# A change to a kernel

A Trainium2 kernel in Tile for eight cores. Each change is traced through the code before it is run; then its result is given, and at the end why.

## The inputs

From the reference program:

~~~python
kernel_name = 'mk_prb_d1_jaxref_r4_d8c6cd'
~~~

The reference program's inputs, by name, type and shape, before any split over the cores:

~~~text
L0_attn_x: bfloat16 [8, 1024, 256]
L0_attn_in_proj_w: bfloat16 [1160, 256]
L0_attn_conv_w: bfloat16 [640, 4]
L0_attn_conv_b: bfloat16 [640]
L0_attn_dt_bias: bfloat16 [8]
L0_attn_lambda_base: bfloat16 [8, 32]
L0_attn_theta_base: bfloat16 [8, 32]
L0_attn_theta_w1: bfloat16 [256, 48]
L0_attn_theta_w2: bfloat16 [48, 256]
L0_attn_viscosity_eta: bfloat16 [8, 32]
L0_attn_D: bfloat16 [8]
L0_attn_norm_w: bfloat16 [512]
L0_attn_out_proj_w: bfloat16 [256, 512]
L0_ffn_router_w: bfloat16 [256, 8]
L0_ffn_router_b: bfloat16 [8]
L0_ffn_expert_w: bfloat16 [8, 256, 256]
L0_ffn_expert_b: bfloat16 [8, 256]
~~~

## The kernel

This version passes the check below.

~~~python
from contextlib import ExitStack
import concourse.tile as tile
from concourse import mybir
BF = mybir.dt.bfloat16
F32 = mybir.dt.float32
ACT = mybir.ActivationFunctionType
ALU = mybir.AluOpType
AX = mybir.AxisListType
PI = 3.14159265
TWO_PI = 6.283185
INV_2PI = 1.0 / 6.283185307179586
MAGIC = 12582912.0
LIM = 85.0
CORES = ("core_a", "core_b", "hbm")
def input_shard_spec():
    return {"L0_attn_x": (CORES, None, None)}
def bc(ap, axis, n):
    u = ap.unsqueeze(axis)
    shape = list(u.shape)
    shape[axis] = n
    return u.to_broadcast(shape)
def kernel(tc, ins, outs):
    nc = tc.nc
    out = outs[0]
    V, S, G, T, Y = nc.vector, nc.scalar, nc.gpsimd, nc.tensor, nc.sync
    x_d = ins["L0_attn_x"]
    win_d = ins["L0_attn_in_proj_w"]
    cw_d = ins["L0_attn_conv_w"]
    cb_d = ins["L0_attn_conv_b"]
    with ExitStack() as es:
        cp = es.enter_context(tc.sbuf_pool(name="const", bufs=1))
        wpc = es.enter_context(tc.sbuf_pool(name="workc", bufs=2))
        mp = es.enter_context(tc.sbuf_pool(name="mid", bufs=1))
        xpool = es.enter_context(tc.sbuf_pool(name="xpool", bufs=2))
        es.enter_context(tc.manual_schedule())
        early = ExitStack()
        es.callback(early.close)
        ap_ = early.enter_context(tc.sbuf_pool(name="early", bufs=1))
        wpa = early.enter_context(tc.sbuf_pool(name="worka", bufs=2))
        pp = es.enter_context(tc.psum_pool(name="ps", bufs=8))
        dp = es.enter_context(tc.tile_pool(name="dram", bufs=1, space=tile.bass.MemoryType.DRAM))
        es.enter_context(nc.allow_non_contiguous_dma(reason="small parameter loads"))
        es.enter_context(nc.allow_low_precision(reason="bf16 operands"))
        def C(name, shape, dt=BF):
            return cp.tile(shape, dt, name=name)
        def M(name, shape, dt=BF, tag=None):
            return mp.tile(shape, dt, name=name, tag=tag or name)
        def A(name, shape, dt=BF, tag=None):
            return ap_.tile(shape, dt, name=name, tag=tag or name)
        def ps(shape, dt=F32):
            full = pp.tile([128, 512] if dt == F32 else [128, 1024], dt, name="psb", tag="psb")
            n = 1
            for s in shape[1:]:
                n *= s
            ap = full[: shape[0], :n]
            if len(shape) == 3:
                ap = ap.rearrange("p (a b) -> p a b", a=shape[1])
            elif len(shape) == 4:
                ap = ap.rearrange("p (a b c) -> p a b c", a=shape[1], b=shape[2])
            return ap
        x_sb = C("x_sb", [128, 8, 256])
        xv = x_d[0].rearrange("(n p) d -> p n d", p=128)
        xn = M("xn", [128, 8, 256], tag="xn_dg")
        xT = M("xT", [128, 2, 1024], tag="xin_xT")
        wzxT = M("wzxT", [128, 2, 1024])
        t1a = A("t1a", [49, 1024])
        wbk = A("wbk", [128, 4, 256], tag="wbk_bcs")
        wbT = A("wbT", [128, 2, 4, 128], tag="wbT_wo")
        wzx = A("wzx", [128, 8, 256])
        wdt = A("wdt", [8, 256])
        w1 = A("w1", [128, 2, 48])
        w2a = A("w2a", [49, 256])
        wbc = A("wbc", [128, 256])
        cwall = A("cwall", [128, 5, 4])
        etlb = A("etlb", [128, 2, 2])
        cbbc = A("cbbc", [128, 1])
        dtb = A("dtb", [128, 8])
        rw = A("rw", [128, 2, 8])
        rbb = A("rbb", [128, 8])
        db = A("db", [128, 8])
        cbx = M("cbx", [1, 512])
        nw = A("nw", [128, 4])
        ew = C("ew", [128, 2, 8, 256])
        eb = C("eb", [8, 256])
        ident = C("ident", [128, 128])
        ones = C("ones", [128, 128])
        negh = C("negh", [128, 8], F32)
        mask = C("mask", [128, 128])
        dmat = C("dmat", [128, 2, 2, 2, 128])
        ud = C("ud", [128, 2, 2, 2, 1024])
        S.preload_act_table_set("natural_log_exp_and_others")
        Y.dma_start(x_sb[:, 0:4], xv[:, 0:4])
        S.dma_start(x_sb[:, 4:8], xv[:, 4:8])
        Y.dma_start(wdt[:], win_d[1152:1160])
        S.dma_start(cwall[:], cw_d.rearrange("(c p) k -> p c k", p=128))
        Y.dma_start(wbc[:], win_d[1024:1152])
        Y.dma_start(w1[:], ins["L0_attn_theta_w1"].rearrange("(c p) e -> p c e", p=128))
        S.dma_start(rw[:], ins["L0_ffn_router_w"].rearrange("(c p) e -> p c e", p=128))
        Y.dma_start(w2a[:48], ins["L0_attn_theta_w2"][:, :])
        S.dma_start(w2a[48:49], ins["L0_attn_theta_base"].rearrange("h k -> (h k)").unsqueeze(0))
        S.dma_start(etlb[:, 0], ins["L0_attn_viscosity_eta"].rearrange("(c j) k -> (j k) c", j=4))
        S.dma_start(etlb[:, 1], ins["L0_attn_lambda_base"].rearrange("(c j) k -> (j k) c", j=4))
        Y.dma_start(wzx[:, 4:8], win_d[512:1024].rearrange("(c p) d -> p c d", p=128))
        Y.dma_start(cbx[:], cb_d[0:512].unsqueeze(0))
        Y.dma_start(wzx[:, 0:4], win_d[0:512].rearrange("(c p) d -> p c d", p=128))
        for kk in range(2):
            Y.dma_start(ew[:, kk], ins["L0_ffn_expert_w"][:, kk * 128 : kk * 128 + 128].rearrange("e p d -> p e d"))
        Y.dma_start(eb[:], ins["L0_ffn_expert_b"][:, :])
        Y.dma_start(nw[:], ins["L0_attn_norm_w"].rearrange("(c p) -> p c", p=128))
        G.memset(negh[:], -0.5)
        G.memset(ident[:], 1.0)
        G.affine_select(ident[:], ident[:], [[-1, 128]], ALU.is_equal, 0.0, base=0, channel_multiplier=1)
        G.dma_start(dtb[:], ins["L0_attn_dt_bias"][:].partition_broadcast(128))
        G.dma_start(rbb[:], ins["L0_ffn_router_b"][:].partition_broadcast(128))
        G.dma_start(db[:], ins["L0_attn_D"][:].partition_broadcast(128))
        for g in range(2):
            for r in range(2):
                q = g * 2 + r
                G.dma_start(cbbc[32 * q : 32 * q + 32], cb_d[512 + 64 * g : 576 + 64 * g].rearrange("(k r) -> k r", r=2)[:, r : r + 1])
        udf = ud[:].rearrange("p a b c t -> p (a b c t)")
        V.memset(ones[:], 1.0)
        one8 = A("one8", [128, 8], F32)
        V.memset(one8[:], 1.0)
        lim = A("lim", [128, 128])
        V.memset(lim[:], LIM)
        hpi = A("hpi", [128, 1], F32)
        V.memset(hpi[:], PI / 2)
        wei = A("wei", [128, 8], F32)
        xnT = C("xnT", [128, 2, 1028])
        V.memset(xnT[:, :, 0:4], 0.0)
        V.memset(udf[:, 0:4096].bitcast(F32), 0.0)
        id2 = A("id2", [128, 64])
        sel = A("sel", [128, 64, 32])
        st = A("st", [128, 8, 6], F32)
        mv = A("mv", [128, 8, 2], F32)
        rstd = A("rstd", [128, 8], F32)
        for hf in range(2):
            sl = slice(4 * hf, 4 * hf + 4)
            for n in range(4 * hf, 4 * hf + 4):
                V.bn_stats(st[:, n], x_sb[:, n])
            for n in range(4 * hf, 4 * hf + 4):
                V.bn_aggr(mv[:, n], st[:, n])
            V.tensor_scalar(rstd[:, sl], mv[:, sl, 1], 1e-5, None, ALU.add)
            G.tensor_tensor(rstd[:, sl], rstd[:, sl], negh[:, 0:4], ALU.pow)
            if hf == 0:
                G.iota(wei[:], [[-1, 8]], base=8, channel_multiplier=0, allow_small_or_imprecise_dtypes=True)
        pr = ps([128, 8, 8])
        pdd = ps([128, 8, 8])
        for hf in range(2):
            p0 = ps([128, 2, 512], BF)
            for kk in range(2):
                for n in range(4):
                    T.transpose(p0[:, kk, n * 128 : n * 128 + 128], x_sb[:, 4 * hf + n, kk * 128 : kk * 128 + 128], ident[:])
            S.copy(xT[:, :, 512 * hf : 512 * hf + 512], p0)
            for n in range(4 * hf, 4 * hf + 4):
                V.tensor_scalar(xn[:, n], x_sb[:, n], mv[:, n, 0:1], rstd[:, n : n + 1], ALU.subtract, ALU.mult)
            if hf == 0:
                V.tensor_tensor(id2[:], ident[:, 0:64], ident[:, 64:128], ALU.add)
        def wz_t(i):
            p = ps([128, 2, 512], BF)
            for kk in range(2):
                for c in range(4):
                    T.transpose(p[:, kk, c * 128 : c * 128 + 128], wzx[:, 4 * i + c, kk * 128 : kk * 128 + 128], ident[:])
            S.copy(wzxT[:, :, 512 * i : 512 * i + 512], p)
        wdtT = A("wdtT", [128, 2, 8])
        pw = ps([128, 2, 8], BF)
        for kk in range(2):
            T.transpose(pw[:, kk], wdt[:, kk * 128 : kk * 128 + 128], ident[:8, :8])
        V.tensor_copy(wdtT[:], pw)
        pcs = ps([128, 8])
        for kk in range(2):
            T.matmul(pcs, ones[:], rw[:, kk], start=kk == 0, stop=kk == 1)
        wz_t(1)
        for hf in range(2):
            p1 = ps([128, 2, 512], BF)
            for kk in range(2):
                for n in range(4):
                    T.transpose(p1[:, kk, n * 128 : n * 128 + 128], xn[:, 4 * hf + n, kk * 128 : kk * 128 + 128], ident[:])
            (S.copy if hf else V.tensor_copy)(xnT[:, :, 4 + 512 * hf : 516 + 512 * hf], p1)
            for n in range(4 * hf, 4 * hf + 4):
                for kk in range(2):
                    T.matmul(pr[:, n], xT[:, kk, n * 128 : n * 128 + 128], rw[:, kk], start=kk == 0, stop=kk == 1)
        wz_t(0)
        pt1 = []
        for hf in range(2):
            for n in range(4 * hf, 4 * hf + 4):
                for kk in range(2):
                    T.matmul(pdd[:, n], xnT[:, kk, 4 + n * 128 : 132 + n * 128], wdtT[:, kk], start=kk == 0, stop=kk == 1)
        for hf in range(2):
            p = ps([48, 512])
            for kk in range(2):
                T.matmul(p, w1[:, kk], xnT[:, kk, 4 + 512 * hf : 516 + 512 * hf], start=kk == 0, stop=kk == 1)
            pt1.append(p)
        G.tensor_copy(sel[:], bc(id2[:], 2, 32))
        G.memset(t1a[:], 1.0)
        G.memset(mask[:], 1.0)
        G.affine_select(mask[:], mask[:], [[1, 128]], ALU.is_ge, 0.0, base=0, channel_multiplier=-1)
        da = A("da", [128, 8, 8], F32)
        dab = A("dab", [128, 8, 8], F32)
        dt = A("dt", [128, 8, 8], F32)
        lg = A("lg", [128, 8, 8], F32)
        l2 = A("l2", [128, 8, 8], F32)
        l3 = A("l3", [128, 8, 8], F32)
        lm = A("lm", [128, 8], F32)
        gate = A("gate", [128, 8], F32)
        oh = A("oh", [128, 8, 8])
        cs = A("cs", [128, 8], F32)
        ohT = M("ohT", [8, 1024])
        ohd = dp.tile([8, 8, 128], BF, name="ohd")
        etl = A("etl", [128, 2, 2], F32)
        V.tensor_copy(etl[:], etlb[:])
        nwf = A("nwf", [128, 4], F32)
        V.tensor_copy(nwf[:], nw[:])
        V.tensor_copy(cs[:], pcs)
        V.tensor_tensor(l2[:], bc(cs[:], 1, 8), bc(mv[:, :, 0], 2, 8), ALU.mult)
        for k in range(4):
            V.tensor_scalar(wbk[:, k], wbc[:], cwall[:, 4, k : k + 1], None, ALU.mult)
        V.tensor_tensor(lg[:], pr, l2[:], ALU.subtract)
        V.tensor_tensor(lg[:], lg[:], bc(rstd[:], 2, 8), ALU.mult)
        V.tensor_tensor(da[:], pdd, bc(dtb[:], 1, 8), ALU.add)
        V.scalar_tensor_tensor(dab[:], da[:], -1.0, da[:], ALU.mult, ALU.max)
        V.tensor_tensor(lg[:], lg[:], bc(rbb[:], 1, 8), ALU.add)
        V.tensor_reduce(lm[:], lg[:], AX.X, ALU.max)
        S.activation(dab[:], dab[:], ACT.Exp, scale=-1.0)
        S.activation(dab[:], dab[:], ACT.Ln, bias=one8[:, 0:1])
        V.tensor_tensor(lg[:], lg[:], bc(lm[:], 2, 8), ALU.subtract)
        S.activation(l2[:], lg[:], ACT.Exp)
        S.preload_act_table_set("silu_and_others")
        for hf in range(2):
            S.activation(t1a[:48, 512 * hf : 512 * hf + 512], pt1[hf], ACT.Tanh)
        pwb = ps([128, 2, 4, 128], BF)
        for kk in range(2):
            for k in range(4):
                T.transpose(pwb[:, kk, k], wbk[:, k, kk * 128 : kk * 128 + 128], ident[:])
        V.scalar_tensor_tensor(dt[:], da[:], 0.0, dab[:], ALU.max, ALU.add)
        dhl = A("dhl", [128, 2, 64])
        dtf = dt[:].rearrange("p n h -> p (n h)")
        V.tensor_copy(dhl[:, 0], dtf)
        V.tensor_tensor(dhl[:, 1], dtf, dhl[:, 0], ALU.subtract)
        pdt = ps([128, 128], BF)
        T.transpose(pdt, dhl[:].rearrange("p a b -> p (a b)"), ident[:])
        dtT = A("dtT", [128, 128])
        V.scalar_tensor_tensor(l3[:], lg[:], 0.0, bc(wei[:], 1, 8), ALU.is_ge, ALU.mult)
        V.tensor_copy(dtT[:], pdt)
        V.tensor_reduce(lm[:], l3[:], AX.X, ALU.max)
        V.tensor_reduce(gate[:], l2[:], AX.X, ALU.add)
        V.tensor_tensor(l3[:], l3[:], bc(lm[:], 2, 8), ALU.is_equal)
        V.reciprocal(gate[:], gate[:])
        V.tensor_tensor(oh[:], l3[:], bc(gate[:], 2, 8), ALU.mult)
        def router2():
            poh = ps([8, 1024], BF)
            for n in range(8):
                T.transpose(poh[:, n * 128 : n * 128 + 128], oh[:, n], ident[:])
            V.tensor_copy(ohT[:], poh)
            Y.dma_start(ohd[:].rearrange("n e t -> e n t"), ohT[:].rearrange("e (n t) -> e n t", n=8))
        eu = M("eu", [128, 2, 1024])
        ev = M("ev", [128, 2, 1024])
        co = M("co", [128, 2, 1024])
        si = M("si", [128, 2, 1024])
        ldt = M("ldt", [128, 2, 1024], F32)
        plast = A("plast", [128, 2], F32)
        FD = C("FD", [128, 2, 8], F32)
        class Th:
            pass
        def theta_pe(hf):
            ths = [Th(), Th()]
            sl = slice(512 * hf, 512 * hf + 512)
            for h in range(2):
                th = ths[h]
                q = ps([128, 4, 128])
                for n in range(4):
                    i = 8 * (4 * hf + n) + 4 * h
                    T.matmul(q[:, n], sel[:, i : i + 4].rearrange("p j k -> p (j k)"), dtT[:], start=True, stop=True)
                th.q = q.rearrange("p n t -> p (n t)")
                th.p = ps([128, 512])
                T.matmul(th.p, w2a[:, h * 128 : h * 128 + 128], t1a[:, sl], start=True, stop=True)
            return ths
        def theta_a(hf, ths):
            sl = slice(512 * hf, 512 * hf + 512)
            for h in range(2):
                th = ths[h]
                th.dtr = mp.tile([128, 512], F32, name="dtr", tag="dtr", bufs=4)
                th.thc = wpa.tile([128, 512], F32, name="thc", tag="thc", bufs=3)
                th.thd = wpa.tile([128, 512], F32, name="thd", tag="thd", bufs=3)
                th.ph = th.thc
                S.copy(th.dtr[:], th.q)
                V.tensor_scalar(th.thc[:], th.p, PI / 2, -PI / 2, ALU.min, ALU.max)
                S.activation(ldt[:, h, sl], th.thc[:], ACT.Square)
                G.tensor_scalar(ldt[:, h, sl], ldt[:, h, sl], etl[:, 0, h : h + 1], etl[:, 1, h : h + 1], ALU.mult, ALU.add)
                G.tensor_tensor(ldt[:, h, sl], ldt[:, h, sl], th.dtr[:], ALU.mult)
                V.scalar_tensor_tensor(th.thd[:], th.thc[:], INV_2PI, th.q, ALU.mult, ALU.mult)
            for h in range(2):
                th = ths[h]
                init = 0.0 if hf == 0 else plast[:, h : h + 1]
                V.tensor_tensor_scan(th.ph[:], bc(one8[:, 0], 1, 512), th.thd[:], init, ALU.mult, ALU.add)
                if hf == 0:
                    V.tensor_copy(plast[:, h : h + 1], th.ph[:, 511:512])
                V.tensor_scalar(th.thd[:], th.ph[:], MAGIC, MAGIC, ALU.add, ALU.subtract)
                G.tensor_tensor(th.ph[:], th.ph[:], th.thd[:], ALU.subtract)
            for h in range(2):
                for n in range(4):
                    tl = slice(512 * hf + 128 * n, 512 * hf + 128 * n + 128)
                    V.tensor_tensor_scan(ldt[:, h, tl], ldt[:, h, tl], lim[:], 0.0, ALU.add, ALU.min)
            return ths
        def theta_sin(hf, ths):
            sl = slice(512 * hf, 512 * hf + 512)
            for h in range(2):
                th = ths[h]
                S.activation(si[:, h, sl], th.ph[:], ACT.Sin, scale=TWO_PI)
                S.activation(th.thd[:], th.ph[:], ACT.Abs)
                S.activation(co[:, h, sl], th.thd[:], ACT.Sin, scale=-TWO_PI, bias=hpi[:])
        def theta_exp(hf, ths):
            sl = slice(512 * hf, 512 * hf + 512)
            S.activation(eu[:, :, sl], ldt[:, :, sl], ACT.Exp, scale=-1.0)
            S.activation(ev[:, :, sl], ldt[:, :, sl], ACT.Exp)
            a, b = (1, 5) if hf == 0 else (5, 8)
            S.activation(FD[:, :, a:b], ldt[:].rearrange("p h (n t) -> p h n t", t=128)[:, :, a - 1 : b - 1, 127], ACT.Exp, scale=-1.0)
            for h in range(2):
                G.tensor_tensor(ev[:, h, sl], ev[:, h, sl], ths[h].dtr[:], ALU.mult)
        bcs = A("bcs", [128, 1024], tag="wbk_bcs")
        bcd = dp.tile([2, 4, 32, 512], BF, name="bcd")
        rep = M("rep", [128, 4, 1024])
        def bcproj(hf):
            sl = slice(512 * hf, 512 * hf + 512)
            p = ps([128, 512])
            for i, (k, kk) in enumerate([(k, kk) for k in range(4) for kk in range(2)]):
                T.matmul(p, wbT[:, kk, k], xnT[:, kk, 1 + k + 512 * hf : 513 + k + 512 * hf], start=i == 0, stop=i == 7)
            S.activation(bcs[:, sl], p, ACT.Silu, bias=cbbc[:])
            Y.dma_start(bcd[hf].rearrange("q k t -> (q k) t"), bcs[:, sl])
            for j in range(4):
                Y.dma_start(rep[32 * j : 32 * j + 32, :, sl], bcd[hf].rearrange("q k t -> k q t"))
        vv = C("vv", [128, 2, 2, 1024])
        uu = C("uu", [128, 2, 2, 1024])
        def uv(hf, g):
            sl = slice(512 * hf, 512 * hf + 512)
            def W(nm):
                return mp.tile([128, 2, 512], BF, name=nm, tag=nm, bufs=1)
            def rp(q):
                return bc(rep[:, q, sl], 1, 2)
            e, tr = (ev, "es") if g else (eu, "es")
            es_ = W(tr)
            ec = e[:, :, sl]
            V.tensor_tensor(es_[:], ec, si[:, :, sl], ALU.mult)
            yield
            V.tensor_tensor(ec, ec, co[:, :, sl], ALU.mult)
            yield
            es_ = es_[:]
            Br, Bi, Cr, Ci = rp(0), rp(1), rp(2), rp(3)
            if g == 0:
                todo = ((uu[:, 0], Cr, ec, Ci, es_, ALU.subtract), (uu[:, 1], Cr, es_, Ci, ec, ALU.add))
            else:
                todo = ((vv[:, 0], Br, ec, Bi, es_, ALU.add), (vv[:, 1], Br, es_, Bi, ec, ALU.subtract))
            for dst, a, b, c, d, op in todo:
                ta, tb = W("ta"), W("tb")
                V.tensor_tensor(ta[:], b, a, ALU.mult)
                yield
                V.tensor_tensor(tb[:], d, c, ALU.mult)
                yield
                V.tensor_tensor(dst[:, :, sl], ta[:], tb[:], op)
                yield
            if g == 0:
                for j in range(4):
                    Y.dma_start(ud[32 * j : 32 * j + 32, :, :, j % 2, sl].rearrange("p a b t -> p (a b) t"), uu[32 * j : 32 * j + 32, :, :, sl].rearrange("p a b t -> p (a b) t"))
        zs = C("zs", [128, 4, 1024])
        xs = C("xs", [128, 8, 512])
        def proj(i, hf, c):
            p = ps([128, 512])
            for kk in range(2):
                T.matmul(p, wzxT[:, kk, i * 512 + c * 128 : i * 512 + c * 128 + 128], xnT[:, kk, 4 + 512 * hf : 516 + 512 * hf], start=kk == 0, stop=kk == 1)
            return p
        def xproj(hf):
            for c in range(4):
                S.copy(xin[:, c, 4 + 512 * hf : 516 + 512 * hf], proj(1, hf, c))
        def zproj(hf, cs_=range(4)):
            for c in cs_:
                S.activation(zs[:, c, 512 * hf : 512 * hf + 512], proj(0, hf, c), ACT.Silu)
        def conv(n):
            p = ps([128, 512])
            T.matmul(p, ones[0:1, :], cbx[:], start=True, stop=False, skip_group_check=True)
            for c in range(4):
                for k in range(4):
                    T.matmul(p[:, c * 128 : c * 128 + 128], xin[:, c, 1 + k + n * 128 : 129 + k + n * 128], dg[:, c, k], start=False, stop=c == 3 and k == 3, skip_group_check=True)
            S.activation(xs[:, n], p, ACT.Silu)
        t0 = C("t0", [128, 8, 256], F32)
        ohbs = {}
        def ohb_load(m):
            o = xpool.tile([128, 2, 8, 128], BF, name="ohb", tag="ohb")
            Y.dma_start(o[:].rearrange("p n e t -> p (n e t)"), ohd[2 * m : 2 * m + 2].rearrange("n e t -> (n e t)").partition_broadcast(128))
            ohbs[2 * m], ohbs[2 * m + 1] = o[:, 0], o[:, 1]
        def moe_xe(n, E):
            xe = xpool.tile([128, 2, 8, 128], BF, name="xe", tag="xe")
            for kk in range(2):
                E.tensor_tensor(xe[:, kk], bc(xnT[:, kk, 4 + n * 128 : 132 + n * 128], 1, 8), ohbs[n], ALU.mult)
            return xe
        def moe_mm(n, xe):
            pm = ps([128, 256])
            T.matmul(pm, ident[:], x_sb[:, n], start=True, stop=False)
            T.matmul(pm, ohT[:, n * 128 : n * 128 + 128], eb[:], start=False, stop=False)
            for e in range(8):
                for kk in range(2):
                    T.matmul(pm, xe[:, kk, e], ew[:, kk, e], start=False, stop=e == 7 and kk == 1)
            S.copy(t0[:, n], pm)
        woT = C("woT", [128, 4, 256])
        dg = M("dg", [128, 4, 4, 128], tag="xn_dg")
        xin = M("xin", [128, 4, 1028], tag="xin_xT")
        G.memset(xin[:, :, 0:4], 0.0)
        G.tensor_tensor(dg[:].rearrange("p c k t -> p (c k) t"), bc(ident[:], 1, 16), bc(cwall[:, 0:4].rearrange("p c k -> p (c k)"), 2, 128), ALU.mult)
        Sbd = []
        for i in range(2):
            sb = C("Sbd%d" % i, [128, 2, 2, 128])
            G.memset(sb[:].rearrange("p a b c -> p (a b c)").bitcast(F32), 0.0)
            Sbd.append(sb)
        G.memset(udf[:, 4096:8192].bitcast(F32), 0.0)
        for kk in range(2):
            S.copy(
                wbT[:, kk].rearrange("p t (g r k) -> p (t g) r k", g=2, r=2),
                pwb[:, kk].rearrange("p t (g k r) -> p (t g) r k", g=2, r=2),
            )
        th0 = theta_pe(0)
        theta_a(0, th0)
        router2()
        bcproj(0)
        th1 = theta_pe(1)
        for j in range(2):
            for h in range(2):
                G.tensor_tensor(dmat[:, j, h], bc(ident[:], 1, 2), bc(db[:, 4 * h + 2 * j : 4 * h + 2 * j + 2], 2, 128), ALU.mult)
        ohb_load(0)
        ohb_load(1)
        theta_sin(0, th0)
        theta_a(1, th1)
        theta_exp(0, th0)
        xproj(0)
        xproj(1)
        S.preload_act_table_set("silu_and_others")
        bcproj(1)
        wo = A("wo", [128, 2, 512], tag="wbT_wo")
        Y.dma_start(wo[:], ins["L0_attn_out_proj_w"].rearrange("(c p) e -> p c e", p=128))
        for _ in uv(0, 0):
            pass
        xes = {}
        xes[0] = moe_xe(0, G)
        conv(0)
        conv(1)
        theta_sin(1, th1)
        conv(2)
        conv(3)
        zproj(0)
        xes[1] = moe_xe(1, G)
        ohb_load(2)
        moe_mm(0, xes[0])
        theta_exp(1, th1)
        S.preload_act_table_set("silu_and_others")
        conv(4)
        for _ in uv(0, 1):
            pass
        p = ps([128, 4, 256], BF)
        for c in range(4):
            for dd in range(2):
                T.transpose(p[:, c, dd * 128 : dd * 128 + 128], wo[:, dd, c * 128 : c * 128 + 128], ident[:])
        for c in range(4):
            S.activation(woT[:, c], p[:, c], ACT.Copy, scale=nwf[:, c : c + 1])
        def uv1():
            for g in range(2):
                yield from uv(1, g)
        filler = uv1()
        def fill(k):
            for _ in range(k):
                next(filler, None)
        early.close()
        lp = es.enter_context(tc.sbuf_pool(name="late", bufs=1, reuse_waits="tile"))
        S32 = C("S32", [128, 2, 2, 64], F32)
        every = lp.tile([128, 8, 8, 256], BF, name="every")
        mine = C("mine", [128, 8, 256])
        wp = wpc
        def m_mm(n):
            tsl = slice(n * 128, n * 128 + 128)
            pj = [ps([128, 2, 256]) for _ in range(2)]
            for j in range(2):
                T.matmul(pj[j].rearrange("p a b -> p (a b)"), ident[:], dmat[:, j].rearrange("p h a t -> p (h a t)"), start=True, stop=False, skip_group_check=True)
            for h in range(2):
                for ri in range(2):
                    for j in range(2):
                        rs = slice(64 * j, 64 * j + 64)
                        T.matmul(pj[j][:, h], vv[rs, ri, h, tsl], ud[rs, ri, h, :, tsl], start=False, stop=h == 1 and ri == 1, tile_position=(64 * j, 0), skip_group_check=True)
            return pj
        def m_ev(pj):
            ms = wp.tile([128, 8, 128], BF, name="ms", tag="ms")
            for j in range(2):
                V.tensor_tensor(ms[:, 4 * j : 4 * j + 4], pj[j].rearrange("p h (a t) -> p (h a) t", a=2), bc(mask[:], 1, 4), ALU.mult)
            return ms
        def y_mm(n, ms):
            tsl = slice(n * 128, n * 128 + 128)
            py = [ps([128, 2, 128]) for _ in range(2)]
            for j in range(2):
                for h in range(2):
                    for i in range(2):
                        hd = 4 * h + 2 * j + i
                        T.matmul(py[j][64 * i : 64 * i + 64, h], xs[:, n, hd * 64 : hd * 64 + 64], ms[:, 4 * j + 2 * h + i], start=h == 0, stop=n == 0 and h == 1, skip_group_check=True)
            if n:
                for h in range(2):
                    for ri in range(2):
                        for j in range(2):
                            rs = slice(64 * j, 64 * j + 64)
                            T.matmul(py[j][:, h], Sbd[n % 2][rs, ri, h], uu[rs, ri, h, tsl], start=False, stop=h == 1 and ri == 1, tile_position=(64 * j, 0), skip_group_check=True)
            return py
        def v_t(n):
            tsl = slice(n * 128, n * 128 + 128)
            pv = ps([128, 4, 128], BF)
            for ri in range(2):
                for h in range(2):
                    T.transpose(pv[:, ri * 2 + h], vv[:, ri, h, tsl], ident[:])
            vT = wp.tile([128, 4, 128], BF, name="vT", tag="vT")
            S.copy(vT[:], pv)
            return vT
        def s_mm(n, vT):
            pd = ps([128, 2, 2, 64])
            for ri in range(2):
                for h in range(2):
                    for j in range(4):
                        hd = 4 * h + j
                        T.matmul(pd[32 * j : 32 * j + 32, ri, h], vT[:, ri * 2 + h, 32 * j : 32 * j + 32], xs[:, n, hd * 64 : hd * 64 + 64], start=True, stop=True, tile_position=(0, 32 * j))
            return pd
        def s_up(n, pd):
            if n == 0:
                V.tensor_copy(S32[:], pd)
            else:
                for h in range(2):
                    V.scalar_tensor_tensor(S32[:, :, h], S32[:, :, h], FD[:, h, n : n + 1], pd[:, :, h], ALU.mult, ALU.add)
            Fb = bc(bc(FD[:, :, n + 1], 1, 2), 3, 64)
            Sb = wp.tile([128, 2, 2, 64], BF, name="Sb", tag="Sb")
            G.tensor_tensor(Sb[:], S32[:], Fb, ALU.mult)
            for j in range(4):
                d = Sbd[(n + 1) % 2][32 * j : 32 * j + 32, :, :, 64 * (j % 2) : 64 * (j % 2) + 64]
                if j < 2:
                    G.tensor_copy(d, Sb[32 * j : 32 * j + 32])
                else:
                    S.copy(d, Sb[32 * j : 32 * j + 32])
        def g_ev(n, py):
            tsl = slice(n * 128, n * 128 + 128)
            g = wp.tile([128, 4, 128], BF, name="g", tag="g")
            for j in range(2):
                V.tensor_tensor(g[:, j::2], py[j], zs[:, j::2, tsl], ALU.mult)
            g2 = wp.tile([128, 4, 128], BF, name="g2", tag="g2", bufs=1)
            S.activation(g2[:], g[:], ACT.Square)
            return g, g2
        def o_mm(g, g2):
            po = ps([128, 257])
            for c in range(4):
                T.matmul(po[:, 256:257], g2[:, c], ones[:, 0:1], start=c == 0, stop=c == 3)
            for c in range(4):
                T.matmul(po[:, 0:256], g[:, c], woT[:, c], start=c == 0, stop=c == 3)
            return po
        def rg_(po):
            rg = wp.tile([128, 1], F32, name="rg", tag="rg")
            V.tensor_scalar(rg[:], po[:, 256:257], 1.0 / 512, 1e-5, ALU.mult, ALU.add)
            G.tensor_tensor(rg[:], rg[:], negh[:, 0:1], ALU.pow)
            return rg
        vT = v_t(0)
        pj = m_mm(0)
        pd = s_mm(0, vT)
        ms = m_ev(pj)
        xes[2] = moe_xe(2, G)
        fill(4)
        pend = None
        with tc.collective(replica_groups=[list(range(8))], shared_outs=[every[:]], sems=8) as cc:
            def finish(n, po, rg):
                V.scalar_tensor_tensor(mine[:, n], po[:, 0:256], rg[:], t0[:, n], ALU.mult, ALU.add)
                inc = cc.remote_dma_broadcast_einops(every[:, n], mine[:, n], remote_sem=cc.sems[n], repeat="R p f -> S p R f")
                cc.wait_inc(cc.sems[n], inc, acquire=[every[:, n]])
            def store(n):
                Y.dma_start(out[:, n * 128 : n * 128 + 128].rearrange("r p d -> p r d"), every[:, n])
            extra = {0: ("m1",), 1: ("c5", "m2"), 2: ("z0", "c6", "m3"), 3: ("z1", "c7", "m4"), 4: ("m5",), 5: ("m6",), 6: ("m7",)}
            fills = {0: 4, 1: 4, 2: 4}
            for n in range(8):
                if n < 7:
                    s_up(n, pd)
                if n < 6:
                    vT = v_t(n + 1)
                if pend:
                    po = o_mm(*pend)
                    rg = rg_(po)
                py = y_mm(n, ms)
                if n < 7:
                    pj = m_mm(n + 1)
                g, g2 = g_ev(n, py)
                if n < 6:
                    pd = s_mm(n + 1, vT)
                for t in extra.get(n, ()):
                    k = int(t[1])
                    if t[0] == "m":
                        moe_mm(k, xes[k])
                        if k == 1:
                            xes[3] = moe_xe(3, G)
                            ohb_load(3)
                    elif t[0] == "c":
                        conv(k)
                    else:
                        zproj(1, (2 * k, 2 * k + 1))
                if n < 7:
                    ms = m_ev(pj)
                if pend:
                    finish(n - 1, po, rg)
                if n > 1:
                    store(n - 2)
                pend = (g, g2)
                fill(fills.get(n, 0))
                if 0 < n < 5:
                    xes[n + 3] = moe_xe(n + 3, V)
            po = o_mm(*pend)
            rg = rg_(po)
            finish(7, po, rg)
            store(6)
            store(7)
~~~

## The check

Each version is built for the chip and then run in the instruction-level simulator with its race detector on. The run must end, and the outputs must be finite and agree with the reference within bounds. A version can fail by a data race, a semaphore race, a deadlock, NaN or inf, wrong values, a read of memory that it has not written, or a refusal by the build. The simulator fills memory that was never written with NaN and refuses most reads of bytes that still belong to an earlier tile. Tile gives a tile its slot at its first write; tiles of one tag take their slots in the order in which the code first writes them, while other ready work may be reordered; a deadlock over slots is found when the kernel is built.

## Change 1, to the kernel above

~~~diff
--- before.py
+++ after.py
@@ -11,6 +11,7 @@
 INV_2PI = 1.0 / 6.283185307179586
 MAGIC = 12582912.0
 LIM = 85.0
+OHB = 4
 CORES = ("core_a", "core_b", "hbm")
 def input_shard_spec():
     return {"L0_attn_x": (CORES, None, None)}
@@ -87,7 +88,6 @@
         negh = C("negh", [128, 8], F32)
         mask = C("mask", [128, 128])
         dmat = C("dmat", [128, 2, 2, 2, 128])
-        ud = C("ud", [128, 2, 2, 2, 1024])
         S.preload_act_table_set("natural_log_exp_and_others")
         Y.dma_start(x_sb[:, 0:4], xv[:, 0:4])
         S.dma_start(x_sb[:, 4:8], xv[:, 4:8])
@@ -102,11 +102,13 @@
         S.dma_start(etlb[:, 1], ins["L0_attn_lambda_base"].rearrange("(c j) k -> (j k) c", j=4))
         Y.dma_start(wzx[:, 4:8], win_d[512:1024].rearrange("(c p) d -> p c d", p=128))
         Y.dma_start(cbx[:], cb_d[0:512].unsqueeze(0))
+        wo = A("wo", [128, 2, 512])
+        Y.dma_start(nw[:], ins["L0_attn_norm_w"].rearrange("(c p) -> p c", p=128))
+        Y.dma_start(wo[:], ins["L0_attn_out_proj_w"].rearrange("(c p) e -> p c e", p=128))
         Y.dma_start(wzx[:, 0:4], win_d[0:512].rearrange("(c p) d -> p c d", p=128))
         for kk in range(2):
             Y.dma_start(ew[:, kk], ins["L0_ffn_expert_w"][:, kk * 128 : kk * 128 + 128].rearrange("e p d -> p e d"))
         Y.dma_start(eb[:], ins["L0_ffn_expert_b"][:, :])
-        Y.dma_start(nw[:], ins["L0_attn_norm_w"].rearrange("(c p) -> p c", p=128))
         G.memset(negh[:], -0.5)
         G.memset(ident[:], 1.0)
         G.affine_select(ident[:], ident[:], [[-1, 128]], ALU.is_equal, 0.0, base=0, channel_multiplier=1)
@@ -117,7 +119,6 @@
             for r in range(2):
                 q = g * 2 + r
                 G.dma_start(cbbc[32 * q : 32 * q + 32], cb_d[512 + 64 * g : 576 + 64 * g].rearrange("(k r) -> k r", r=2)[:, r : r + 1])
-        udf = ud[:].rearrange("p a b c t -> p (a b c t)")
         V.memset(ones[:], 1.0)
         one8 = A("one8", [128, 8], F32)
         V.memset(one8[:], 1.0)
@@ -128,7 +129,6 @@
         wei = A("wei", [128, 8], F32)
         xnT = C("xnT", [128, 2, 1028])
         V.memset(xnT[:, :, 0:4], 0.0)
-        V.memset(udf[:, 0:4096].bitcast(F32), 0.0)
         id2 = A("id2", [128, 64])
         sel = A("sel", [128, 64, 32])
         st = A("st", [128, 8, 6], F32)
@@ -210,7 +210,6 @@
         etl = A("etl", [128, 2, 2], F32)
         V.tensor_copy(etl[:], etlb[:])
         nwf = A("nwf", [128, 4], F32)
-        V.tensor_copy(nwf[:], nw[:])
         V.tensor_copy(cs[:], pcs)
         V.tensor_tensor(l2[:], bc(cs[:], 1, 8), bc(mv[:, :, 0], 2, 8), ALU.mult)
         for k in range(4):
@@ -247,6 +246,7 @@
         V.tensor_tensor(l3[:], l3[:], bc(lm[:], 2, 8), ALU.is_equal)
         V.reciprocal(gate[:], gate[:])
         V.tensor_tensor(oh[:], l3[:], bc(gate[:], 2, 8), ALU.mult)
+        V.tensor_copy(nwf[:], nw[:])
         def router2():
             poh = ps([8, 1024], BF)
             for n in range(8):
@@ -358,9 +358,6 @@
                 yield
                 V.tensor_tensor(dst[:, :, sl], ta[:], tb[:], op)
                 yield
-            if g == 0:
-                for j in range(4):
-                    Y.dma_start(ud[32 * j : 32 * j + 32, :, :, j % 2, sl].rearrange("p a b t -> p (a b) t"), uu[32 * j : 32 * j + 32, :, :, sl].rearrange("p a b t -> p (a b) t"))
         zs = C("zs", [128, 4, 1024])
         xs = C("xs", [128, 8, 512])
         def proj(i, hf, c):
@@ -384,15 +381,16 @@
         t0 = C("t0", [128, 8, 256], F32)
         ohbs = {}
         def ohb_load(m):
-            o = xpool.tile([128, 2, 8, 128], BF, name="ohb", tag="ohb")
+            o = xpool.tile([128, 2, 8, 128], BF, name="ohb", tag="ohb", bufs=3)
             Y.dma_start(o[:].rearrange("p n e t -> p (n e t)"), ohd[2 * m : 2 * m + 2].rearrange("n e t -> (n e t)").partition_broadcast(128))
             ohbs[2 * m], ohbs[2 * m + 1] = o[:, 0], o[:, 1]
-        def moe_xe(n, E):
-            xe = xpool.tile([128, 2, 8, 128], BF, name="xe", tag="xe")
-            for kk in range(2):
-                E.tensor_tensor(xe[:, kk], bc(xnT[:, kk, 4 + n * 128 : 132 + n * 128], 1, 8), ohbs[n], ALU.mult)
-            return xe
-        def moe_mm(n, xe):
+        xes = {}
+        def moe_xe(n, kk, E):
+            if kk == 0:
+                xes[n] = xpool.tile([128, 2, 8, 128], BF, name="xe", tag="xe", bufs=3)
+            E.tensor_tensor(xes[n][:, kk], bc(xnT[:, kk, 4 + n * 128 : 132 + n * 128], 1, 8), ohbs[n], ALU.mult)
+        def moe_mm(n):
+            xe = xes[n]
             pm = ps([128, 256])
             T.matmul(pm, ident[:], x_sb[:, n], start=True, stop=False)
             T.matmul(pm, ohT[:, n * 128 : n * 128 + 128], eb[:], start=False, stop=False)
@@ -410,7 +408,6 @@
             sb = C("Sbd%d" % i, [128, 2, 2, 128])
             G.memset(sb[:].rearrange("p a b c -> p (a b c)").bitcast(F32), 0.0)
             Sbd.append(sb)
-        G.memset(udf[:, 4096:8192].bitcast(F32), 0.0)
         for kk in range(2):
             S.copy(
                 wbT[:, kk].rearrange("p t (g r k) -> p (t g) r k", g=2, r=2),
@@ -419,46 +416,42 @@
         th0 = theta_pe(0)
         theta_a(0, th0)
         router2()
-        bcproj(0)
-        th1 = theta_pe(1)
-        for j in range(2):
-            for h in range(2):
-                G.tensor_tensor(dmat[:, j, h], bc(ident[:], 1, 2), bc(db[:, 4 * h + 2 * j : 4 * h + 2 * j + 2], 2, 128), ALU.mult)
-        ohb_load(0)
-        ohb_load(1)
-        theta_sin(0, th0)
-        theta_a(1, th1)
-        theta_exp(0, th0)
-        xproj(0)
-        xproj(1)
-        S.preload_act_table_set("silu_and_others")
-        bcproj(1)
-        wo = A("wo", [128, 2, 512], tag="wbT_wo")
-        Y.dma_start(wo[:], ins["L0_attn_out_proj_w"].rearrange("(c p) e -> p c e", p=128))
-        for _ in uv(0, 0):
-            pass
-        xes = {}
-        xes[0] = moe_xe(0, G)
-        conv(0)
-        conv(1)
-        theta_sin(1, th1)
-        conv(2)
-        conv(3)
-        zproj(0)
-        xes[1] = moe_xe(1, G)
-        ohb_load(2)
-        moe_mm(0, xes[0])
-        theta_exp(1, th1)
-        S.preload_act_table_set("silu_and_others")
-        conv(4)
-        for _ in uv(0, 1):
-            pass
         p = ps([128, 4, 256], BF)
         for c in range(4):
             for dd in range(2):
                 T.transpose(p[:, c, dd * 128 : dd * 128 + 128], wo[:, dd, c * 128 : c * 128 + 128], ident[:])
         for c in range(4):
             S.activation(woT[:, c], p[:, c], ACT.Copy, scale=nwf[:, c : c + 1])
+        bcproj(0)
+        th1 = theta_pe(1)
+        dbv = db[:].rearrange("p (h j b) -> p b j h", h=2, j=2)
+        for b in range(2):
+            for jj in range(2):
+                G.tensor_tensor(dmat[:, b, jj], bc(ident[:], 1, 2), bc(dbv[:, b, jj], 2, 128), ALU.mult)
+        for m in range(3):
+            ohb_load(m)
+        theta_sin(0, th0)
+        theta_a(1, th1)
+        xproj(0)
+        xproj(1)
+        theta_exp(0, th0)
+        theta_exp(1, th1)
+        S.preload_act_table_set("silu_and_others")
+        for k in range(3):
+            for kk in range(2):
+                moe_xe(k, kk, G)
+        bcproj(1)
+        for _ in uv(0, 0):
+            pass
+        for k in range(4):
+            conv(k)
+        theta_sin(1, th1)
+        zproj(0)
+        for k in range(4, 8):
+            conv(k)
+        moe_mm(0)
+        for _ in uv(0, 1):
+            pass
         def uv1():
             for g in range(2):
                 yield from uv(1, g)
@@ -472,21 +465,32 @@
         every = lp.tile([128, 8, 8, 256], BF, name="every")
         mine = C("mine", [128, 8, 256])
         wp = wpc
-        def m_mm(n):
+        def m_half(n, pj, jj):
             tsl = slice(n * 128, n * 128 + 128)
-            pj = [ps([128, 2, 256]) for _ in range(2)]
-            for j in range(2):
-                T.matmul(pj[j].rearrange("p a b -> p (a b)"), ident[:], dmat[:, j].rearrange("p h a t -> p (h a t)"), start=True, stop=False, skip_group_check=True)
+            for b in range(2):
+                T.matmul(pj[b], ident[:], dmat[:, b, jj], start=jj == 0 or n == 7, stop=False, skip_group_check=True)
             for h in range(2):
                 for ri in range(2):
-                    for j in range(2):
-                        rs = slice(64 * j, 64 * j + 64)
-                        T.matmul(pj[j][:, h], vv[rs, ri, h, tsl], ud[rs, ri, h, :, tsl], start=False, stop=h == 1 and ri == 1, tile_position=(64 * j, 0), skip_group_check=True)
+                    for b in range(2):
+                        r0 = 32 * (2 * jj + b)
+                        rs = slice(r0, r0 + 32)
+                        T.matmul(pj[b][:, h], vv[rs, ri, h, tsl], uu[rs, ri, h, tsl], start=False, stop=(jj == 1 or n == 7) and h == 1 and ri == 1, tile_position=(r0, 0), skip_group_check=True)
+        def m_a(n):
+            pj = [ps([128, 4, 128]) for _ in range(4 if n == 7 else 2)]
+            m_half(n, [p[:, 0:2] for p in pj[:2]], 0)
+            return n, pj
+        def m_b(a):
+            n, pj = a
+            m_half(n, [p[:, 0:2] for p in pj[2:]] if n == 7 else [p[:, 2:4] for p in pj], 1)
             return pj
         def m_ev(pj):
-            ms = wp.tile([128, 8, 128], BF, name="ms", tag="ms")
-            for j in range(2):
-                V.tensor_tensor(ms[:, 4 * j : 4 * j + 4], pj[j].rearrange("p h (a t) -> p (h a) t", a=2), bc(mask[:], 1, 4), ALU.mult)
+            ms = wp.tile([128, 2, 4, 128], BF, name="ms", tag="ms")
+            for b in range(2):
+                if len(pj) == 4:
+                    for jj in range(2):
+                        V.tensor_tensor(ms[:, b, 2 * jj : 2 * jj + 2], pj[2 * jj + b][:, 0:2], bc(mask[:], 1, 2), ALU.mult)
+                else:
+                    V.tensor_tensor(ms[:, b], pj[b], bc(mask[:], 1, 4), ALU.mult)
             return ms
         def y_mm(n, ms):
             tsl = slice(n * 128, n * 128 + 128)
@@ -495,7 +499,7 @@
                 for h in range(2):
                     for i in range(2):
                         hd = 4 * h + 2 * j + i
-                        T.matmul(py[j][64 * i : 64 * i + 64, h], xs[:, n, hd * 64 : hd * 64 + 64], ms[:, 4 * j + 2 * h + i], start=h == 0, stop=n == 0 and h == 1, skip_group_check=True)
+                        T.matmul(py[j][64 * i : 64 * i + 64, h], xs[:, n, hd * 64 : hd * 64 + 64], ms[:, i, 2 * j + h], start=h == 0, stop=n == 0 and h == 1, skip_group_check=True)
             if n:
                 for h in range(2):
                     for ri in range(2):
@@ -526,21 +530,16 @@
             else:
                 for h in range(2):
                     V.scalar_tensor_tensor(S32[:, :, h], S32[:, :, h], FD[:, h, n : n + 1], pd[:, :, h], ALU.mult, ALU.add)
-            Fb = bc(bc(FD[:, :, n + 1], 1, 2), 3, 64)
-            Sb = wp.tile([128, 2, 2, 64], BF, name="Sb", tag="Sb")
-            G.tensor_tensor(Sb[:], S32[:], Fb, ALU.mult)
             for j in range(4):
-                d = Sbd[(n + 1) % 2][32 * j : 32 * j + 32, :, :, 64 * (j % 2) : 64 * (j % 2) + 64]
-                if j < 2:
-                    G.tensor_copy(d, Sb[32 * j : 32 * j + 32])
-                else:
-                    S.copy(d, Sb[32 * j : 32 * j + 32])
+                rs = slice(32 * j, 32 * j + 32)
+                d = Sbd[(n + 1) % 2][rs, :, :, 64 * (j % 2) : 64 * (j % 2) + 64]
+                G.tensor_tensor(d, S32[rs], bc(bc(FD[rs, :, n + 1], 1, 2), 3, 64), ALU.mult)
         def g_ev(n, py):
             tsl = slice(n * 128, n * 128 + 128)
             g = wp.tile([128, 4, 128], BF, name="g", tag="g")
             for j in range(2):
                 V.tensor_tensor(g[:, j::2], py[j], zs[:, j::2, tsl], ALU.mult)
-            g2 = wp.tile([128, 4, 128], BF, name="g2", tag="g2", bufs=1)
+            g2 = wp.tile([128, 4, 128], BF, name="g2", tag="g2")
             S.activation(g2[:], g[:], ACT.Square)
             return g, g2
         def o_mm(g, g2):
@@ -555,13 +554,16 @@
             V.tensor_scalar(rg[:], po[:, 256:257], 1.0 / 512, 1e-5, ALU.mult, ALU.add)
             G.tensor_tensor(rg[:], rg[:], negh[:, 0:1], ALU.pow)
             return rg
+        fill(2)
+        ma = m_a(0)
         vT = v_t(0)
-        pj = m_mm(0)
         pd = s_mm(0, vT)
+        pj = m_b(ma)
         ms = m_ev(pj)
-        xes[2] = moe_xe(2, G)
-        fill(4)
+        s_up(0, pd)
+        fill(2)
         pend = None
+        ohb_load(3)
         with tc.collective(replica_groups=[list(range(8))], shared_outs=[every[:]], sems=8) as cc:
             def finish(n, po, rg):
                 V.scalar_tensor_tensor(mine[:, n], po[:, 0:256], rg[:], t0[:, n], ALU.mult, ALU.add)
@@ -569,43 +571,38 @@
                 cc.wait_inc(cc.sems[n], inc, acquire=[every[:, n]])
             def store(n):
                 Y.dma_start(out[:, n * 128 : n * 128 + 128].rearrange("r p d -> p r d"), every[:, n])
-            extra = {0: ("m1",), 1: ("c5", "m2"), 2: ("z0", "c6", "m3"), 3: ("z1", "c7", "m4"), 4: ("m5",), 5: ("m6",), 6: ("m7",)}
+            xe_g = {0: ((3, 0),), 1: ((3, 1),), 2: ((4, 0),), 3: ((5, 0),), 4: ((6, 0),), 5: ((7, 0),)}
+            xe_v = {2: ((4, 1),), 3: ((5, 1),), 4: ((6, 1),), 5: ((7, 1),)}
             fills = {0: 4, 1: 4, 2: 4}
             for n in range(8):
                 if n < 7:
-                    s_up(n, pd)
+                    ma = m_a(n + 1)
                 if n < 6:
                     vT = v_t(n + 1)
+                py = y_mm(n, ms)
                 if pend:
                     po = o_mm(*pend)
                     rg = rg_(po)
-                py = y_mm(n, ms)
-                if n < 7:
-                    pj = m_mm(n + 1)
                 g, g2 = g_ev(n, py)
                 if n < 6:
                     pd = s_mm(n + 1, vT)
-                for t in extra.get(n, ()):
-                    k = int(t[1])
-                    if t[0] == "m":
-                        moe_mm(k, xes[k])
-                        if k == 1:
-                            xes[3] = moe_xe(3, G)
-                            ohb_load(3)
-                    elif t[0] == "c":
-                        conv(k)
-                    else:
-                        zproj(1, (2 * k, 2 * k + 1))
+                    s_up(n + 1, pd)
                 if n < 7:
+                    pj = m_b(ma)
+                    moe_mm(n + 1)
                     ms = m_ev(pj)
+                if n < 4:
+                    zproj(1, (n,))
+                for k in xe_g.get(n, ()):
+                    moe_xe(*k, G)
                 if pend:
                     finish(n - 1, po, rg)
                 if n > 1:
                     store(n - 2)
                 pend = (g, g2)
                 fill(fills.get(n, 0))
-                if 0 < n < 5:
-                    xes[n + 3] = moe_xe(n + 3, V)
+                for k in xe_v.get(n, ()):
+                    moe_xe(*k, V)
             po = o_mm(*pend)
             rg = rg_(po)
             finish(7, po, rg)
~~~

### Trace

1. Hunks in order.
- `OHB = 4` is added and never read.
- `ud`, `udf` and its two memsets go (16 KiB per partition).
- `wo` gets its own early tile and its load moves up, with the `nw` load. The `nwf` copy moves below `oh`.
- The DMAs from `uu` to `ud` go.
- `ohb` and `xe` get `bufs=3`. `moe_xe` does one `kk` per call. `moe_mm` reads `xes[n]`.
- The woT transposes move after `router2()`. `dmat` is re-indexed. theta, conv and moe calls are reordered.
- `m_mm` becomes `m_half`/`m_a`/`m_b` with 32-row tiles. `ms` becomes `[128, 2, 4, 128]`.
- `s_up` writes `Sbd` directly on GpSimd. `g2` gets the pool's 2 buffers.
- The loop is reordered; `s_up` runs one trip early.

2. Does `wo` have a writer before the transposes? `Y.dma_start(wo[:], ...)` fills all of `[128, 2, 512]`, and the tile no longer shares `wbT_wo`, so `wbT` keeps its bytes for `bcproj(1)`. `nwf` is written by `V.tensor_copy(nwf[:], nw[:])` before the scaled copies. All of these precede `early.close()`.

3. Space. Const loses 16 KiB. `ohb` and `xe` are 4 KiB each, so xpool gains 8 KiB and early gains 2 KiB. `Sb` (2 x 512 B) leaves and `g2` gains 1 KiB. The sum falls by about 6 KiB.

4. Do head indices agree? Head is 4h + 2j + b. `dbv` splits `db` as (h j b) and permutes to (b, j, h), so `dmat[:, b, jj]` holds ident times db[4h+2jj+b] over h. Rows `r0 = 32 * (2 * jj + b)` are the partition block of that head within h, as in `s_mm`. Output `pj[b]` columns are 2jj+h, `ms[:, b]` keeps that order, and `y_mm` reads `ms[:, i, 2 * j + h]` for `hd = 4 * h + 2 * j + i`. Example: h=1, j=1, i=0 gives head 6, rows 64..95, bank 0, column block 3. Consistent. The zero padding of `ud` is not needed, since K is now exactly one head's 32 rows.

5. Accumulation bits. For n=0, jj=0, the ident matmul has start=True on columns 0..255 and clears the whole 2 KiB bank. At jj=1 it has start=False on columns 256..511, whose bits are clear. The Trainium skill's PSUM page says such a matmul overwrites where the bit is clear, so the D term lands alone. The following row-tile matmuls add. No start=True touches that bank in between, because `pv`, `py`, `po` and `pd` sit in other banks. For n=7 four tiles are used and each half starts its own bank. `m_ev` with `len(pj) == 4` reads `pj[2 * jj + b][:, 0:2]`, matching `pj[:2]` for jj=0 and `pj[2:]` for jj=1.

6. Row tiles in one bank. The skill's PSUM page warns that different row tiles may not write one bank at the same time. Within a half, `pj[0]` gets only row tile 64jj and `pj[1]` only 64jj+32, so simultaneous tiles hit different banks. Across halves, for n<7, bank `pj[0]` gets row tile 0 and later row tile 64. What separates them? Between `m_a(n+1)` and `m_b(ma)` stand full-height matmuls: `v_t` transposes, the first matmuls of `y_mm`, `s_mm`; then the jj=1 ident matmul takes all 128 rows. `s_mm` waits for `vT`, whose `S.copy` waits for the `v_t` transposes issued after `m_a`, and matmuls start and complete in program order, so the first half is complete before `m_b`. Overlap of tile 0 with tile 64 on that bank has no path on the printed order. The full-to-row-tile order on one bank already exists in `y_mm` and the old `m_mm`, but row-tile-to-full is new in a `pj[b]` bank, and whether the detector accepts queue order there is the residual doubt. Start partition 96 is among the skill's row positions 0/32/64/96.

7. PSUM slots, 8 banks. Trip 0: pj 2, pv, py 2, pd, pm, zproj p. `m_ev` precedes `zproj`, so pj is freed by instructions already issued. Trip 3: pj 2, pv, py 2, po, pd, pm make eight, then p takes a bank freed by code already issued. Trip 6: pj0, pj1, py 2, po, pj2, pj3, pm make eight, with earlier tiles all read by code already issued; `po` of trip 5 went with `finish(4)`. Before the loop, `theta_pe(1)` follows poh, woT's p and bcproj's p; th0's four were read in `theta_a(0)`. No bank is requested between `theta_pe(1)` and `theta_a(1)`. No cycle.

8. `xe` slots (3). xe0..2 are written before the loop; `moe_mm(0)` also precedes it. xe3 at n=0 takes xe0's slot. xe4 at n=2 follows `moe_mm(1)` of n=0; xe5 at n=3 follows `moe_mm(2)`; xe6 at n=4, `moe_mm(3)`; xe7 at n=5, `moe_mm(4)`. Are both halves written before use? (3,0) n=0, (3,1) n=1, `moe_mm(3)` n=2; (7,0) and (7,1) n=5, `moe_mm(7)` n=6. Yes. `ohb_load(3)` reuses load 0's slot after `moe_xe(0)` and `moe_xe(1)` were issued.

9. State. `s_up(0, pd)` writes `Sbd[1]` before the loop. In trip n, `s_up(n + 1, pd)` writes `Sbd[n % 2]` after `y_mm(n)` read it, a write-after-read that Tile tracks. `y_mm(7)` reads `Sbd[1]`, written by `s_up(6)` in trip 5. `FD` indices run 1..7, all written by `theta_exp(0)` and `theta_exp(1)`. Operands `d`, `S32[rs]` and the broadcast are all `[32, 2, 2, 64]` in SBUF, so GpSimd may take them. The other blocks of `Sbd` keep their memset zeros.

10. The filler has 16 yields. Fills are 2 + 2 + 4 + 4 + 4 = 16, ending at n=2. `m_a(4)` and `v_t(4)`, the first readers of half 1, come at n=3. `zproj(1, (n,))` finishes c=3 at n=3, before `g_ev(4)`. `conv(0..7)` all precede `y_mm`.

11. theta order. `theta_exp(1)` now precedes `theta_sin(1)`. It needs `ldt` half 1 and `dtr`, both from `theta_a(1)`; `dtr` has 4 buffers. Sin needs `th.ph`, still live in `thc` with no later allocation. The silu set is preloaded after both Exp calls, and Sin ran under it in the earlier order too. All worka readers precede `early.close()`.

12. `finish(n-1)` needs `t0[:, n-1]`: `moe_mm(7)` at n=6 precedes `finish(7)`. Collective calls and stores keep their order.

13. Weighing. Nothing certain was found. The riskiest new access is the second row tile in a shared `pj[b]` bank. If that fails, a PSUM bank conflict would come first. The forecast is a pass.

Verdict before the run: it passes the check (chance of passing: 76 in 100).

### Result

The version passed the check.

## Why change 1 passed

A near version deadlocked:

~~~text
concourse.bass_interp.DeadlockException: Deadlock detected!
Tile ohb_530 (needed by I-531, InstDMACopy from kernel.py::385) is waiting for a slot of tag 'ohb' (without tag= or offset=, a tile's tag is its name) of pool 'xpool' (bufs=2); all of that tag's slots are held by ohb_526, ohb_528.
If the tiles on a line above must be live at the same time, raise bufs= for their tag or give some of them another tag.
Core 0, ins I-632, InstDMACopy from kernel.py::329 deadlocked waiting for instruction I-531, InstDMACopy from kernel.py::385 to start in instruction I-632
[cut]
~~~

From that version to this one (the hunks that bear on the fault; 2 others are left out):

~~~diff
--- before.py
+++ after.py
@@ -382,5 +382,5 @@
         ohbs = {}
         def ohb_load(m):
-            o = xpool.tile([128, 2, 8, 128], BF, name="ohb", tag="ohb", bufs=2)
+            o = xpool.tile([128, 2, 8, 128], BF, name="ohb", tag="ohb", bufs=3)
             Y.dma_start(o[:].rearrange("p n e t -> p (n e t)"), ohd[2 * m : 2 * m + 2].rearrange("n e t -> (n e t)").partition_broadcast(128))
             ohbs[2 * m], ohbs[2 * m + 1] = o[:, 0], o[:, 1]
@@ -429,5 +429,5 @@
             for jj in range(2):
                 G.tensor_tensor(dmat[:, b, jj], bc(ident[:], 1, 2), bc(dbv[:, b, jj], 2, 128), ALU.mult)
-        for m in range(4):
+        for m in range(3):
             ohb_load(m)
         theta_sin(0, th0)
@@ -547,11 +556,13 @@
             return rg
         fill(2)
+        ma = m_a(0)
         vT = v_t(0)
-        pj = m_mm(0)
         pd = s_mm(0, vT)
+        pj = m_b(ma)
         ms = m_ev(pj)
         s_up(0, pd)
         fill(2)
         pend = None
+        ohb_load(3)
         with tc.collective(replica_groups=[list(range(8))], shared_outs=[every[:]], sems=8) as cc:
             def finish(n, po, rg):
~~~

The place that could most easily have broken is the `ohb` tag, because its loads share the `Y` queue with `bcproj(1)`. In the near version `for m in range(4)` issued every load there with `bufs=2`.

The message has `ohb_530` waiting for a slot, `ohb_526` and `ohb_528` holding both, and I-632 (kernel.py::329) waiting for I-531 to start. It does not say which load `ohb_530` is. Likely it is `ohb_load(3)`: load 2 only needs `moe_xe` 0 and 1, which need no later `Y` transfer. Load 3 needs load 1's slot, read last by `moe_xe` 3 in the loop.

That read sits on `G` behind `s_up`, whose `S32` update on `V` stands behind the filler's products with `rep` half 1. `bcproj(1)` brings that half, on `Y` behind the blocked load. I-632 is likely one of its DMAs.

Here `bufs=3` with `range(3)` lets loads 0 to 2 start without a slot wait. `ohb_load(3)`, now below `bcproj(1)`, takes load 0's slot, released by `moe_xe` 0 and 1. Either edit alone would likely break the cycle; not run. The rule comes from the message, and from the order that the kernel's `tc.manual_schedule()` fixes on each engine: a queued instruction then waits for the earlier one to start. The kernel before the change kept two buffers but issued loads 2 and 3 after `bcproj(1)`.

The trace in hindsight. The forecast was right. Step 8 decided the `ohb` risk: "`ohb_load(3)` reuses load 0's slot after `moe_xe(0)` and `moe_xe(1)` were issued". It stopped there and never asked what stands behind a blocked load on `Y`, which is the cycle the near version met. Recounted and right: the 16 fills, eight banks in trips 0 and 6, and the 6 KiB saving. Step 6's doubt, row tile then full height in one `pj[b]` bank, is settled for the simulator's detector only; on a chip it is not run.

To carry over. When loads that rotate through a tag are moved earlier on a DMA queue, find the last reader of the slot each load reuses, and check that this reader does not need a transfer queued behind that load.
